# A change to a kernel

A Trainium2 kernel in raw Bass. Each change is traced through the code before it is run; then its result is given, and at the end why.

## The inputs

From the reference program:

~~~python
kernel_name = 'mk_gnn_preln_d1_gnn_r8_7db78e'
~~~

The reference program's inputs, by name, type and shape:

~~~text
x: float32 [6250, 64]
src: int32 [200000]
dst: int32 [200000]
edge_attr_64: float32 [200000, 64]
L0_gnn_Wq: float32 [3, 64, 64]
L0_gnn_bq: float32 [3, 64]
L0_gnn_Wk: float32 [3, 64, 64]
L0_gnn_bk: float32 [3, 64]
L0_gnn_Wv: float32 [3, 64, 64]
L0_gnn_bv: float32 [3, 64]
L0_gnn_We: float32 [3, 64, 64]
L0_gnn_Ws: float32 [3, 64, 64]
L0_gnn_bs: float32 [3, 64]
L0_gnn_ln_gamma: float32 [2, 64]
L0_gnn_ln_beta: float32 [2, 64]
~~~

## The kernel

This version passes the check below. Parts that the changes do not touch are left out, as marked.

~~~python
from contextlib import ExitStack
import numpy as np
import concourse.bass as bass
from concourse import mybir
F32 = mybir.dt.float32
I32 = mybir.dt.int32
ALU = mybir.AluOpType
ACT = mybir.ActivationFunctionType
AX = mybir.AxisListType.X
N, E, D, LAYERS = 6250, 200000, 64, 3
P = 128
EPS = 1e-5
BLOCKS = -(-N // P)
# ... lines 14 to 25 stand in the diff
NG = 7
GROUPS = BLOCKS // NG
# ... lines 28 to 35 stand in the diff
            return ctx.enter_context(nc.sbuf_tensor(name, shape, dt))
        def sem(name):
            return ctx.enter_context(nc.semaphore(name))
        iota_i = sb("iota_i", [P, STEPS], I32)
        iota_row = sb("iota_row", [P, STEPS])
# ... lines 41 to 103 stand in the diff
        work = sb("work", [P, BLOCKS, D])
        stat = sb("stat", [P, BLOCKS])
        spread = sb("spread", [P, BLOCKS])
        deviation = sb("deviation", [P, BLOCKS])
        inverse = sb("inverse", [P, BLOCKS])
# ... lines 109 to 116 stand in the diff
        wk_sb = sb("wk_sb", [D, ZW])
        wv_sb = sb("wv_sb", [2 * D, D])
        ws_sb = sb("ws_sb", [HW, D])
        wqk = sb("wqk", [D + 1, ZW])
        gamma_sb = sb("gamma_sb", [P, D])
        beta_sb = sb("beta_sb", [P, D])
        bank = [ctx.enter_context(nc.psum_tensor(f"bank{i}", [P, 512], F32)) for i in range(8)]
        dst_row, alpha_row = bank[0], bank[1]
# ... lines 125 to 168 stand in the diff
                sp.dma_start(wk_sb[:, :], w_keys[bass.ds(l, 1), :, :].rearrange("o a b -> (o a) b")).then_inc(weights_in, 16)
            def load_out_weights(l):
                sp.dma_start(wv_sb[:, :], w_values[bass.ds(l, 1), :, :].rearrange("o a b -> (o a) b")).then_inc(s_w, 16)
                sp.dma_start(ws_sb[:, :], w_skip[bass.ds(l, 1), :, :].rearrange("o a b -> (o a) b")).then_inc(s_w, 16)
            def load_norm(l):
                sp.dma_start(gamma_sb[:, :], gamma[bass.ds(l, 1), :].partition_broadcast(P)).then_inc(s_norm, 16)
                sp.dma_start(beta_sb[:, :], beta[bass.ds(l, 1), :].partition_broadcast(P)).then_inc(s_norm, 16)
            def store_h(l):
                sp.wait_ge(h_ready, l + 1)
                sp.dma_start(node_view(h_table), hx[:, :, 0:D]).then_inc(h_stored, 16)
                sp.wait_ge(qq_ready, (l + 1) * GROUPS)
# ... lines 180 to 215 stand in the diff
                load_out_weights(l)
                load_norm(l)
                sp.wait_ge(wqk_ready, l + 1)
                sp.sem_inc(passed_sp, 1)
                load_weights(l + 1)
                edge_phase(l)
# ... lines 222 to 224 left out
            sp.wait_ge(out_ready, 1)
            whole = N // P
            sp.dma_start(out[0:whole * P, :].rearrange("(b p) d -> p b d", p=P), work[:, 0:whole, :]).then_inc(s_out, 16)
            sp.dma_start(out[whole * P:N, :], work[0:N - whole * P, whole, :]).then_inc(s_out, 16)
            sp.wait_ge(s_out, 32)
        @block.gpsimd
# ... lines 231 to 253 stand in the diff
            return t.rearrange("p (o d) -> p o d", o=1).broadcast_to([P, BLOCKS, t.shape[1]])
        @block.vector
        def _(dve):
            V = nc.vector
            def chain(name, base=0):
                n = [0]
                def step(instruction):
                    n[0] += 1
# ... lines 262 to 337 stand in the diff
                did(V.tensor_scalar(spread[:, :], stat[:, :], 1.0 / D, None, ALU.mult))
                did(V.tensor_tensor(work[:, :, :], src, spread_over(spread[:, :], D), ALU.subtract))
                did(V.tensor_tensor(new[:, :, :], work[:, :, :], work[:, :, :], ALU.mult))
                did(V.tensor_reduce(stat[:, :], new[:, :, :], AX, ALU.add))
                V.tensor_scalar(spread[:, :], stat[:, :], 1.0 / D, EPS, ALU.mult, ALU.add).then_inc(variance_ready, 1)
                dve.wait_ge(deviation_ready, n + 1)
# ... lines 344 to 353 left out
                return finish
            def keep_qq(n):
                with dve.Fori(0, GROUPS) as g:
                    dve.wait_ge(qq_done, n * GROUPS + g + 1)
                    for k, i in enumerate(range(0, NG, 3)):
                        m = min(3, NG - i)
# ... lines 360 to 384 stand in the diff
                dve.wait_ge(barred_ready, g + 1)
                dve.wait_ge(alpha_row_ready, g + 1)
                dve.sem_inc(passed_dve, 1)
                V.tensor_tensor_reduce(masked[:, u % 2, :], alpha_row[:, 0:C], barred[:, u % 2, :], 1.0, LOW, ALU.add, ALU.max,
                                       max_step[:, u:u + 1]).then_inc(max_step_ready, 1)
                dve.wait_ge(less_before_ready, g + 1)
# ... lines 391 to 430 stand in the diff
                V.reciprocal(inverse[:, :], stat[:, :]).then_inc(weights_ready, 1)
                dve.wait_ge(weights_ready, l + 1)
                dve.sem_inc(passed_dve, 1)
                with dve.Fori(0, GROUPS) as g:
                    V.tensor_tensor(mean_g[:, :, :], u_all[:, bass.ds(g * NG, NG), 0:2 * D],
                                    spread_over(inverse[:, bass.ds(g * NG, NG)], 2 * D), ALU.mult).then_inc(mean_ready, 1)
# ... lines 437 to 452 left out
            did = chain(last_dve)
# ... lines 454 to 462 left out
        def _(act):
            A = nc.scalar
            def barred_of(g, u):
                act.wait_ge(at_node_ready, g + 1)
                A.activation(barred[:, u % 2, :], at_node[:, u % 2, :], ACT.Copy, bias=LOW, scale=-LOW)\
                    .then_inc(barred_ready, 1)
            def step(g, u, ahead=True):
                act.wait_ge(less_now_ready, g + 2)
                A.activation(prob_row[:, u % 2, :], masked[:, u % 2, :], ACT.Exp, bias=less_now[:, u:u + 1])\
                    .then_inc(prob_row_ready, 1)
# ... lines 473 to 490 stand in the diff
                A.activation(wqk[:, :], bank[7][0:D + 1, 0:ZW], ACT.Copy, scale=float(D) ** -0.5).then_inc(wqk_ready, 1)
                with act.Fori(0, GROUPS) as g:
                    A.activation(hx_g[:, :, 0:D + 1], hx[:, bass.ds(g * NG, NG), 0:D + 1], ACT.Copy).then_inc(hx_g_ready, 1)
                    act.wait_ge(qt_done, n * GROUPS + g + 1)
                    A.activation(ht[0:D + 1, 0:4, :], bank[0][0:D + 1, :].rearrange("p (i n) -> p i n", n=P), ACT.Copy)
                    A.activation(ht[0:D + 1, 4:NG, :], bank[1][0:D + 1, 0:(NG - 4) * P].rearrange("p (i n) -> p i n", n=P),
# ... lines 497 to 519 left out
            outputs(LAYERS - 1)
            act.wait_ge(shifted_ready, 1)
            A.activation(exps[:, :, :], work[:, :, :], ACT.Exp).then_inc(exp_ready, 1)
            act.wait_ge(sum_ready, 1)
            A.activation(deviation[:, :], spread[:, :], ACT.Ln).then_inc(log_ready, 1)
# ... lines 525 to 595 stand in the diff
                pe.wait_ge(wqk_ready, n + 1)
                pe.sem_inc(passed_pe, 1)
                with pe.Fori(0, GROUPS) as g:
                    pe.wait_ge(hx_g_ready, n * GROUPS + g + 1)
                    for i in range(NG):
                        last = T.transpose(bank[i // 4][0:D + 1, (i % 4) * P:(i % 4 + 1) * P],
# ... lines 602 to 604 left out
                    for i in range(NG):
                        last = product(bank[2 + i // 3][:, (i % 3) * ZW:(i % 3 + 1) * ZW], ht[0:D + 1, i, :], wqk[:, :])
                    last.then_inc(qq_done, 1)
                    pe.wait_ge(qq_ready, n * GROUPS + g + 1)
            def outputs(l):
                pe.wait_ge(s_w, (l + 1) * 32)
                pe.sem_inc(passed_pe, 1)
                with pe.Fori(0, GROUPS) as g:
                    pe.wait_ge(mean_ready, l * GROUPS + g + 1)
                    for i in range(NG):
                        last = T.transpose(bank[i // 4][:, (i % 4) * P:(i % 4 + 1) * P],
# ... lines 616 to 618 left out
                    for i in range(NG):
                        last = T.transpose(bank[2 + i // 4][0:HW, (i % 4) * P:(i % 4 + 1) * P],
# ... lines 621 to 624 left out
                    for i in range(NG):
                        product(bank[4][:, i * D:(i + 1) * D], zt[:, i, :], wv_sb[:, :], True, False)
                        last = product(bank[4][:, i * D:(i + 1) * D], ht[:, i, :], ws_sb[:, :], False, True)
# ... lines 628 to 636 left out
def kernel(x, src, dst, edge_attr_64, L0_gnn_Wq, L0_gnn_bq, L0_gnn_Wk, L0_gnn_bk, L0_gnn_Wv, L0_gnn_bv, L0_gnn_We,
# ... lines 638 to 641 left out
    src, dst, edge_attr = np.asarray(src), np.asarray(dst), np.asarray(edge_attr_64)
    wq, wk, wv, we, ws = map(np.asarray, (L0_gnn_Wq, L0_gnn_Wk, L0_gnn_Wv, L0_gnn_We, L0_gnn_Ws))
    bq, bk, bv, bs = (np.asarray(b)[:, None, :] for b in (L0_gnn_bq, L0_gnn_bk, L0_gnn_bv, L0_gnn_bs))
    def turned(a):
        return a.transpose(0, 2, 1)
    dst_padded = np.concatenate([dst, np.full(EPAD - E, FAR, dst.dtype)])
# ... lines 648 to 655 stand in the diff
        "w_values": np.concatenate([wv, we], axis=1),
        "w_skip": np.concatenate([ws, bs, bv], axis=1),
        "gamma": np.asarray(L0_gnn_ln_gamma),
        "beta": np.asarray(L0_gnn_ln_beta),
    }
# ... lines 661 to 665 left out
~~~

## The check

Each version is built for the chip and then run in the instruction-level simulator with its race detector on. The run must end, and the outputs must be finite and agree with the reference within bounds. A version can fail by a data race, a semaphore race, a deadlock, NaN or inf, wrong values, a read of memory that it has not written, or a refusal by the build. The simulator fills memory that was never written with NaN and refuses most reads of bytes that still belong to an earlier tile. The race detector takes semaphore waits and drains, with what follows from them, as order. Queue order serves between TensorE's matmuls and transposes, except in the row-tile case below; on another engine it does not order a compute instruction's write after an earlier compute instruction's read, whatever the distance. It also counts as data races, when nothing orders them, two engines on one PSUM bank and 32-partition quadrant, reads included; two matmuls from different row tiles of one tiling mode into one bank and quadrant; and two Pool instructions in which different Q7 cores both read or both write the same 16 partitions, the cores being counted from each operand's start partition. A wait on an engine's compute instruction covers its earlier compute instructions. Most reads of SBUF or PSUM bytes last written under another tensor's name are refused, padding included.

## Change 1, to the kernel above

~~~diff
--- before.py
+++ after.py
@@ -14,12 +14,17 @@
 NPAD = BLOCKS * P
 TILES = 4
 C = TILES * P
-LOG_C = C.bit_length() - 1
-SLOTS = 4
-STEPS = -(-(E // C + BLOCKS) // SLOTS) * SLOTS
-ROUNDS = STEPS // SLOTS
-SAMPLE = 32
-EPAD = P * BLOCKS * SAMPLE
+CHUNKS = 392
+SLOTS = 8
+ROUNDS = CHUNKS // SLOTS
+EPAD = CHUNKS * C
+ROWS = EPAD // P
+ROW_BLOCKS = -(-ROWS // P)
+CHUNK_BLOCKS = -(-CHUNKS // P)
+ROW_GROUPS = -(-ROW_BLOCKS // 4)
+STEPS = CHUNKS + BLOCKS - 1
+BODY = 4
+LATE = 4
 FAR = 1 << 20
 ZW = 2 * D + 1
 HW = D + 2
@@ -28,8 +33,8 @@
 LOW = -1e30
 NORM_OPS, MEAN_OPS = 7, 1
 LOWER = -1e35
-assert EPAD >= E + C and GROUPS * NG == BLOCKS
-def program(nc, x, ends, dst_rows, edge_attr, wq_t, w_keys, w_values, w_skip, gamma, beta, out):
+assert EPAD >= E and CHUNKS % SLOTS == 0 and STEPS % BODY == 0 and GROUPS * NG == BLOCKS
+def program(nc, x, src_rows, dst_rows, dst_last, edge_attr, wq_t, w_keys, w_values, w_skip, gamma, beta, out):
     h_table = nc.dram_tensor("h_table", (NPAD, D), F32).ap()
     with ExitStack() as ctx:
         def sb(name, shape, dt=F32):
@@ -41,63 +46,36 @@
         iota_pi = sb("iota_pi", [P, 1], I32)
         iota_p = sb("iota_p", [P, 1])
         ident = sb("ident", [P, P])
-        ones = sb("ones", [P, 1])
-        dst_all = sb("dst_all", [P, BLOCKS * SAMPLE], I32)
-        below = sb("below", [P, BLOCKS + 1, BLOCKS])
-        limits = sb("limits", [P, BLOCKS + 1])
-        limit_p = sb("limit_p", [P, 1])
-        coarse = sb("coarse", [P, BLOCKS + 1])
-        row_f = sb("row_f", [P, 1])
-        row_i = sb("row_i", [P, 1], I32)
-        window = sb("window", [P, SAMPLE], I32)
-        fine = sb("fine", [P, SAMPLE])
-        fine_n = sb("fine_n", [P, 1])
-        start_col = sb("start_col", [P, 1])
-        shift_a = sb("shift_a", [P, P])
-        shift_b = sb("shift_b", [P, P])
-        next_less = sb("next_less", [P, P])
-        less_prev = sb("less_prev", [P, P])
-        earlier = sb("earlier", [P, P])
-        n_edges = sb("n_edges", [P, 1])
-        end_col = sb("end_col", [P, 1])
-        end_step = sb("end_step", [P, 1])
-        n_i = sb("n_i", [P, 1], I32)
-        n_shifted = sb("n_shifted", [P, 1], I32)
-        n_steps = sb("n_steps", [P, 1])
-        first_step = sb("first_step", [P, 1])
-        base = sb("base", [P, 1])
-        base_step = sb("base_step", [P, 1])
-        begun = sb("begun", [P, STEPS])
-        left_f = sb("left_f", [1, STEPS])
-        left_i = sb("left_i", [1, STEPS], I32)
-        left_t = sb("left_t", [1, STEPS], I32)
-        left_n = sb("left_n", [1, STEPS])
-        step_tiles = sb("step_tiles", [1, STEPS], I32)
-        is_later = sb("is_later", [P, P])
-        at_f = sb("at_f", [1, STEPS])
-        at_c = sb("at_c", [1, STEPS])
-        step_edge = sb("step_edge", [1, STEPS], I32)
-        step_block = sb("step_block", [1, STEPS], I32)
+        rows_f = sb("rows_f", [P, 2, ROW_BLOCKS, P])
+        dst_f = sb("dst_f", [P, ROW_BLOCKS * P])
+        src_i = sb("src_i", [P, ROW_BLOCKS * P], I32)
+        last_i = sb("last_i", [P, CHUNK_BLOCKS], I32)
+        last_b = sb("last_b", [P, CHUNK_BLOCKS], I32)
+        last_f = sb("last_f", [P, CHUNK_BLOCKS])
+        chunk_i = sb("chunk_i", [P, CHUNK_BLOCKS], I32)
+        chunk_f = sb("chunk_f", [P, CHUNK_BLOCKS])
+        steps_to = sb("steps_to", [P, CHUNK_BLOCKS])
+        ones_pp = sb("ones_pp", [P, P])
+        at_chunk = sb("at_chunk", [P, STEPS])
+        step_chunk = sb("step_chunk", [1, STEPS], I32)
+        chunk_steps = sb("chunk_steps", [1, CHUNK_BLOCKS * P], I32)
         node_0 = sb("node_0", [P, STEPS])
         same = sb("same", [P, STEPS])
         cap = sb("cap", [P, STEPS])
-        pair = sb("pair", [P, SLOTS, TILES * 2], I32)
+        index = sb("index", [P, SLOTS, TILES], I32)
         z = sb("z", [P, SLOTS, TILES, ZW])
-        instead = sb("instead", [1, SLOTS * TILES], I32)
-        qq = sb("qq", [P, SLOTS, ZW])
-        rel = sb("rel", [P, SLOTS, TILES])
-        alpha = sb("alpha", [P, SLOTS, TILES])
+        rel = sb("rel", [P, BODY, TILES])
+        alpha = sb("alpha", [P, BODY, TILES])
         at_node = sb("at_node", [P, 2, C])
         barred = sb("barred", [P, 2, C])
         masked = sb("masked", [P, 2, C])
         prob_row = sb("prob_row", [P, 2, C])
         weigh = sb("weigh", [P, 2, TILES, P])
         scratch_z = sb("scratch_z", [P, TILES, ZW])
-        less_before = sb("less_before", [P, SLOTS])
-        max_step = sb("max_step", [P, SLOTS])
-        less_now = sb("less_now", [P, SLOTS])
-        rescale = sb("rescale", [P, SLOTS])
-        total = sb("total", [P, SLOTS, ZW])
+        less_before = sb("less_before", [P, BODY])
+        max_step = sb("max_step", [P, BODY])
+        less_now = sb("less_now", [P, BODY])
+        rescale = sb("rescale", [P, BODY])
         x_in = sb("x_in", [P, BLOCKS, D])
         hx = sb("hx", [P, BLOCKS, HW])
         new = sb("new", [P, BLOCKS, D])
@@ -109,8 +87,11 @@
         u_all = sb("u_all", [P, BLOCKS, ZW])
         mean_g = sb("mean_g", [P, NG, 2 * D])
         hx_g = sb("hx_g", [P, NG, HW])
-        exps = sb("exps", [P, BLOCKS, D])
+        exps = u_all[:, :, 0:D]
         qq_all = sb("qq_all", [P, BLOCKS, ZW])
+        rows_i = qq_all[:, :, :].rearrange("p b d -> p (b d)")[:, 0:2 * ROW_BLOCKS * P].bitcast(I32)\
+            .rearrange("p (k b e) -> p k b e", k=2, e=P)
+        over = work[:, :, :].rearrange("p b d -> p (b d)")[:, 0:CHUNK_BLOCKS * STEPS].rearrange("p (k s) -> p k s", s=STEPS)
         zt = sb("zt", [P, NG, P])
         ht = sb("ht", [HW, NG, P])
         wq_sb = sb("wq_sb", [D, D + 1])
@@ -125,44 +106,51 @@
         q_edge = [bank[2], bank[3]]
         sums = bank[4]
         weigh_t = bank[5]
-        s_x, s_dst, s_w, s_norm, weights_in = map(sem, (
-            "s_x", "s_dst", "s_w", "s_norm", "weights_in"))
-        s_iota, prep_dve, prep_dve2, coarse_ready, pe_prep = map(sem, (
-            "s_iota", "prep_dve", "prep_dve2", "coarse_ready", "pe_prep"))
-        row_ready, s_window, start_ready, n_steps_ready, base_ready = map(sem, (
-            "row_ready", "s_window", "start_ready", "n_steps_ready", "base_ready"))
-        begun_ready, base_step_ready, s_table, rel_ready, dst_row_ready = map(sem, (
-            "begun_ready", "base_step_ready", "s_table", "rel_ready", "dst_row_ready"))
-        at_node_ready, barred_ready, q_edge_ready, alpha_ready, alpha_row_ready = map(sem, (
-            "at_node_ready", "barred_ready", "q_edge_ready", "alpha_ready", "alpha_row_ready"))
-        max_step_ready, less_before_ready, less_now_ready, prob_row_ready, weigh_t_ready = map(sem, (
-            "max_step_ready", "less_before_ready", "less_now_ready", "prob_row_ready", "weigh_t_ready"))
-        tiles_ready, end_ready, end_step_ready, rescale_ready, weigh_ready = map(sem, (
-            "tiles_ready", "end_ready", "end_step_ready", "rescale_ready", "weigh_ready"))
-        sums_ready, total_ready, total_kept, norm_dve, variance_ready = map(sem, (
-            "sums_ready", "total_ready", "total_kept", "norm_dve", "variance_ready"))
-        deviation_ready, h_ready, h_stored, wqk_done, wqk_ready = map(sem, (
-            "deviation_ready", "h_ready", "h_stored", "wqk_done", "wqk_ready"))
-        qt_done, qt_ready, qq_done, qq_ready, mean_dve = map(sem, (
-            "qt_done", "qt_ready", "qq_done", "qq_ready", "mean_dve"))
-        mean_ready, weights_ready, hx_g_ready, hx_h_ready, zt_done = map(sem, (
-            "mean_ready", "weights_ready", "hx_g_ready", "hx_h_ready", "zt_done"))
-        zt_ready, ht_done, ht_ready, new_done, new_ready = map(sem, (
-            "zt_ready", "ht_done", "ht_ready", "new_done", "new_ready"))
-        last_dve, shifted_ready, exp_ready, sum_ready, log_ready = map(sem, (
-            "last_dve", "shifted_ready", "exp_ready", "sum_ready", "log_ready"))
-        out_ready, s_out = map(sem, (
-            "out_ready", "s_out"))
-        pair_loaded = [sem(f"pair_loaded{u}") for u in range(SLOTS)]
+        s_x, s_rows, s_last, rows_ready, rows_turned = map(sem, (
+            "s_x", "s_rows", "s_last", "rows_ready", "rows_turned"))
+        rows_kept, over_ready, steps_turned, table_dve, index_ready = map(sem, (
+            "rows_kept", "over_ready", "steps_turned", "table_dve", "index_ready"))
+        slot_free, chunk_ready, s_w, s_norm, weights_in = map(sem, (
+            "slot_free", "chunk_ready", "s_w", "s_norm", "weights_in"))
+        s_iota, prep_dve, pe_prep, s_table, rel_ready = map(sem, (
+            "s_iota", "prep_dve", "pe_prep", "s_table", "rel_ready"))
+        dst_row_ready, at_node_ready, barred_ready, q_edge_ready, alpha_ready = map(sem, (
+            "dst_row_ready", "at_node_ready", "barred_ready", "q_edge_ready", "alpha_ready"))
+        alpha_row_ready, max_step_ready, less_before_ready, less_now_ready, prob_row_ready = map(sem, (
+            "alpha_row_ready", "max_step_ready", "less_before_ready", "less_now_ready", "prob_row_ready"))
+        weigh_t_ready, rescale_ready, weigh_ready, sums_ready, total_ready = map(sem, (
+            "weigh_t_ready", "rescale_ready", "weigh_ready", "sums_ready", "total_ready"))
+        norm_dve, variance_ready, deviation_ready, h_ready, h_stored = map(sem, (
+            "norm_dve", "variance_ready", "deviation_ready", "h_ready", "h_stored"))
+        wqk_done, wqk_ready, qt_done, qt_ready, qq_done = map(sem, (
+            "wqk_done", "wqk_ready", "qt_done", "qt_ready", "qq_done"))
+        qq_ready, mean_dve, mean_ready, weights_ready, hx_g_ready = map(sem, (
+            "qq_ready", "mean_dve", "mean_ready", "weights_ready", "hx_g_ready"))
+        hx_h_ready, zt_done, zt_ready, ht_done, ht_ready = map(sem, (
+            "hx_h_ready", "zt_done", "zt_ready", "ht_done", "ht_ready"))
+        new_done, new_ready, last_dve, shifted_ready, exp_ready = map(sem, (
+            "new_done", "new_ready", "last_dve", "shifted_ready", "exp_ready"))
+        sum_ready, log_ready, out_ready, s_out = map(sem, (
+            "sum_ready", "log_ready", "out_ready", "s_out"))
         edge_loaded = [sem(f"edge_loaded{u}") for u in range(SLOTS)]
         h_loaded = [sem(f"h_loaded{u}") for u in range(SLOTS)]
         passed_sp, passed_pool, passed_dve, passed_pe = map(sem, ("passed_sp", "passed_pool", "passed_dve", "passed_pe"))
         block = ctx.enter_context(nc.Block())
+        def block_of(s, c):
+            return (s - c).with_bounds(min_val=0, max_val=BLOCKS - 1)
         def node_view(t):
             return t.rearrange("(b p) d -> p b d", p=P)
         @block.sync
         def _(sp):
-            sp.dma_start(dst_all[:, :], dst_rows.rearrange("(p k) c -> p (k c)", p=P)).then_inc(s_dst, 16)
+            whole = ROWS // P
+            for k, rows in enumerate((dst_rows, src_rows)):
+                sp.dma_start(rows_i[:, k, 0:whole, :], rows[0:whole * P, :].rearrange("(b p) e -> p b e", p=P)).then_inc(s_rows, 16)
+                sp.dma_start(rows_i[0:ROWS - whole * P, k, whole, :], rows[whole * P:ROWS, :]).then_inc(s_rows, 16)
+            whole = CHUNKS // P
+            sp.wait_ge(s_last, 1)
+            sp.dma_start(last_i[:, 0:whole], dst_last[0:whole * P, :].rearrange("(k p) o -> p (k o)", p=P),
+                         allow_slow_non_contiguous=True).then_inc(s_last, 16)
+            sp.dma_start(last_i[0:CHUNKS - whole * P, whole:whole + 1], dst_last[whole * P:CHUNKS, :]).then_inc(s_last, 16)
             sp.dma_start(x_in[:, :, :], node_view(x)).then_inc(s_x, 16)
             def load_weights(l):
                 sp.dma_start(wq_sb[:, :], wq_t[bass.ds(l, 1), :, :].rearrange("o a b -> (o a) b")).then_inc(weights_in, 16)
@@ -180,36 +168,31 @@
                 sp.sem_inc(passed_sp, 1)
                 sp.wait_ge(h_stored, (l + 1) * 16)
                 sp.sem_inc(passed_sp, 1)
-            def load_step(s, u):
-                at = sp.value_load(step_edge[0:1, bass.ds(s, 1)], min_val=0, max_val=E)
-                b = sp.value_load(step_block[0:1, bass.ds(s, 1)], min_val=0, max_val=BLOCKS - 1)
-                sp.dma_start(pair[:, u, :].rearrange("p (k o) -> p k o", o=2), ends[bass.ds(at, C), :].rearrange("(k p) o -> p k o", p=P))\
-                    .then_inc(pair_loaded[u], 16)
-                sp.dma_start(z[:, u, :, D:2 * D], edge_attr[bass.ds(at, C), :].rearrange("(k p) d -> p k d", p=P))\
+            def load_chunk(l, c, u):
+                sp.sem_inc(slot_free, 1)
+                sp.dma_start(z[:, u, :, D:2 * D], edge_attr[bass.ds(c * C, C), :].rearrange("(k p) d -> p k d", p=P))\
                     .then_inc(edge_loaded[u], 16)
-                sp.dma_start(qq[:, u, :], qq_all[:, bass.ds(b, 1), :].rearrange("p o d -> p (o d)"))\
-                    .then_inc(edge_loaded[u], 16)
-            def keep_total(l, s, u):
-                b = sp.value_load(step_block[0:1, bass.ds(s, 1)], min_val=0, max_val=BLOCKS - 1)
-                sp.wait_ge(total_ready, l * STEPS + s + 2)
-                sp.wait_ge(total_kept, (l * STEPS + s + SLOTS) * 16)
-                sp.dma_start(u_all[:, bass.ds(b, 1), :].rearrange("p o d -> p (o d)"), total[:, u, :])\
-                    .then_inc(total_kept, 16)
+            def tell_chunk(n, u):
+                sp.wait_ge(edge_loaded[u], n * 16)
+                sp.sem_inc(passed_sp, 1)
+                sp.wait_ge(h_loaded[u], n * 16 * TILES)
+                sp.sem_inc(chunk_ready, 1)
             def edge_phase(l):
                 for u in range(SLOTS):
-                    load_step(u, u)
+                    load_chunk(l, u, u)
+                    if u >= LATE:
+                        tell_chunk(l * ROUNDS + 1, u - LATE)
                 with sp.Fori(0, ROUNDS - 1) as r:
                     for u in range(SLOTS):
-                        s = r * SLOTS + u
-                        keep_total(l, s, u)
-                        load_step(s + SLOTS, u)
-                for u in range(SLOTS):
-                    s = STEPS - SLOTS + u
-                    keep_total(l, s, u)
+                        c = r * SLOTS + u
+                        steps = sp.value_load(chunk_steps[0:1, bass.ds(c, 1)], min_val=1, max_val=STEPS)
+                        sp.wait_ge(sums_ready, l * STEPS + steps)
+                        load_chunk(l, c + SLOTS, u)
+                        late = u + SLOTS - LATE
+                        tell_chunk(l * ROUNDS + r + 1 + late // SLOTS, late % SLOTS)
+                for u in range(SLOTS - LATE, SLOTS):
+                    tell_chunk((l + 1) * ROUNDS, u)
             load_weights(0)
-            sp.wait_ge(total_ready, 1)
-            for u in range(SLOTS):
-                sp.dma_start(u_all[:, u, :], total[:, u, :]).then_inc(total_kept, 16)
             sp.wait_ge(s_table, 1)
             store_h(0)
             with sp.Fori(0, LAYERS - 1) as l:
@@ -231,23 +214,26 @@
         def _(pool):
             pool.iota(iota_i[:, :], [[1, STEPS]], base=0, channel_multiplier=0).then_inc(s_iota, 1)
             pool.iota(iota_pi[:, :], [[0, 1]], base=0, channel_multiplier=1).then_inc(s_iota, 1)
-            pool.wait_ge(row_ready, 1)
-            pool.indirect_dma_start(window[0:BLOCKS + 1, :], None, dst_rows[:, :],
-                                    bass.IndirectOffsetOnAxis(ap=row_i[0:BLOCKS + 1, 0:1], axis=0)).then_inc(s_window, 16)
-            pool.wait_ge(tiles_ready, 1)
-            with pool.Fori(0, LAYERS) as l, pool.Fori(0, ROUNDS) as r:
-                for u in range(SLOTS):
-                    pool.wait_ge(pair_loaded[u], (l * ROUNDS + r + 1) * 16)
-                    pool.sem_inc(passed_pool, 1)
-                    tiles = pool.value_load(step_tiles[0:1, bass.ds(r * SLOTS + u, 1)], min_val=0, max_val=TILES)
-                    for j in range(TILES):
-                        with pool.If(tiles > j):
+            pool.iota(chunk_i[:, :], [[P, CHUNK_BLOCKS]], base=0, channel_multiplier=1).then_inc(s_iota, 1)
+            pool.wait_ge(rows_kept, 2 * ROW_GROUPS)
+            def index_of(c, u):
+                pool.tensor_copy(index[:, u, :], src_i[:, bass.ds(c * TILES, TILES)]).then_inc(index_ready, 1)
+            with pool.Fori(0, LAYERS) as l:
+                index_of(0, 0)
+                with pool.Fori(0, ROUNDS) as r:
+                    for u in range(SLOTS):
+                        c = r * SLOTS + u
+                        pool.wait_ge(index_ready, l * (CHUNKS + 1) + c + 1)
+                        pool.wait_ge(slot_free, l * CHUNKS + c + 1)
+                        pool.sem_inc(passed_pool, 1)
+                        for j in range(TILES):
                             pool.indirect_dma_start(z[:, u, j, 0:D], None, h_table[:, :],
-                                                    bass.IndirectOffsetOnAxis(ap=pair[:, u, 2 * j:2 * j + 1], axis=0))\
+                                                    bass.IndirectOffsetOnAxis(ap=index[:, u, j:j + 1], axis=0))\
                                 .then_inc(h_loaded[u], 16)
-                        with pool.Else():
-                            pool.dma_start(instead[0:1, u * TILES + j:u * TILES + j + 1], pair[0:1, u, 0:1])\
-                                .then_inc(h_loaded[u], 16)
+                            if j == 0:
+                                index_of(c + 1, (u + 1) % SLOTS)
+                pool.wait_ge(index_ready, (l + 1) * (CHUNKS + 1))
+                pool.sem_inc(passed_pool, 1)
         def spread_over(t, n):
             return t.rearrange("p (b o) -> p b o", o=1).broadcast_to([t.shape[0], t.shape[1], n])
         def per_block(t):
@@ -262,76 +248,46 @@
                     instruction.then_inc(name, 1)
                     dve.wait_ge(name, base + n[0])
                 return step
-            B1 = BLOCKS + 1
             did = chain(prep_dve)
-            V.memset(z[:, :, :, :], 1.0)
+            V.memset(last_i[:, :], FAR).then_inc(s_last, 1)
+            V.memset(z[:, :, :, 2 * D:ZW], 1.0)
             V.memset(hx[:, :, D:HW], 1.0)
-            V.memset(total[:, :, :], 0.0).then_inc(total_ready, 1)
+            V.memset(u_all[:, :, :], 0.0).then_inc(total_ready, 1)
             V.memset(less_now[:, :], -LOW).then_inc(less_now_ready, 1)
-            V.memset(ones[:, :], 1.0)
-            dve.wait_ge(s_iota, 2)
+            V.memset(ones_pp[:, :], 1.0)
+            dve.wait_ge(s_iota, 3)
             V.tensor_copy(iota_row[:, :], iota_i[:, :])
+            V.tensor_copy(chunk_f[:, :], chunk_i[:, :])
             did(V.tensor_copy(iota_p[:, :], iota_pi[:, :]))
-            V.tensor_scalar(limits[:, :], iota_row[:, 0:B1], float(P), None, ALU.mult)
-            V.tensor_scalar(limit_p[:, :], iota_p[:, :], float(P), None, ALU.mult)
-            V.tensor_scalar(shift_a[:, :], iota_row[:, 0:P], 1.0, None, ALU.add)
-            V.tensor_scalar(shift_b[:, :], iota_row[:, 0:P], -1.0, None, ALU.add)
-            V.tensor_scalar(earlier[:, :], iota_row[:, 0:P], iota_p[:, 0:1], None, ALU.is_gt)
-            did(V.tensor_scalar(ident[:, :], iota_row[:, 0:P], iota_p[:, 0:1], None, ALU.is_equal))
-            V.tensor_scalar(next_less[:, :], shift_a[:, :], iota_p[:, 0:1], None, ALU.is_equal)
-            V.tensor_scalar(less_prev[:, :], shift_b[:, :], iota_p[:, 0:1], None, ALU.is_equal)
-            did(V.tensor_scalar(is_later[:, :], iota_p[:, 0:1].broadcast_to([P, P]), 0.0, float(P), ALU.is_gt, ALU.mult))
-            V.tensor_tensor(next_less[:, :], next_less[:, :], ident[:, :], ALU.subtract)
-            V.tensor_tensor(less_prev[:, :], ident[:, :], less_prev[:, :], ALU.subtract)
-            dve.wait_ge(s_dst, 16)
-            samples = dst_all[:, :].rearrange("p (m c) -> p c m", c=SAMPLE)[:, 0:1, :]
-            did(V.tensor_tensor(below[:, :, :], samples.broadcast_to([P, B1, BLOCKS]),
-                                spread_over(limits[:, :], BLOCKS), ALU.is_lt))
-            V.tensor_reduce(coarse[:, :], below[:, :, :], AX, ALU.add).then_inc(coarse_ready, 1)
-            dve.wait_ge(pe_prep, 1)
-            did(V.tensor_scalar(row_f[0:B1, :], bank[0][0:B1, 0:1], -1.0, 0.0, ALU.add, ALU.max))
-            V.tensor_copy(row_i[0:B1, :], row_f[0:B1, :]).then_inc(row_ready, 1)
-            dve.wait_ge(s_window, 16)
-            did(V.tensor_scalar(fine[0:B1, :], window[0:B1, :], limit_p[0:B1, 0:1], None, ALU.is_lt))
-            did(V.tensor_reduce(fine_n[0:B1, :], fine[0:B1, :], AX, ALU.add))
-            V.scalar_tensor_tensor(start_col[0:B1, :], row_f[0:B1, :], float(SAMPLE), fine_n[0:B1, :],
-                                   ALU.mult, ALU.add).then_inc(start_ready, 1)
-            dve.wait_ge(pe_prep, 2)
-            did(V.tensor_scalar(n_edges[0:BLOCKS, :], bank[1][0:BLOCKS, 0:1], float(C - 1), None, ALU.add))
-            did(V.tensor_copy(n_i[0:BLOCKS, :], n_edges[0:BLOCKS, :]))
-            did(V.tensor_scalar(n_shifted[0:BLOCKS, :], n_i[0:BLOCKS, :], LOG_C, None, ALU.arith_shift_right))
-            V.tensor_scalar(n_steps[0:BLOCKS, :], n_shifted[0:BLOCKS, :], 1.0, None, ALU.max).then_inc(n_steps_ready, 1)
-            dve.wait_ge(pe_prep, 3)
-            did(V.tensor_copy(first_step[0:BLOCKS, :], bank[2][0:BLOCKS, 0:1]))
-            V.scalar_tensor_tensor(base[0:BLOCKS, :], first_step[0:BLOCKS, :], -float(C), start_col[0:BLOCKS, :],
-                                   ALU.mult, ALU.add).then_inc(base_ready, 1)
-            V.tensor_tensor(end_col[0:BLOCKS, :], n_edges[0:BLOCKS, :], start_col[0:BLOCKS, :], ALU.add).then_inc(end_ready, 1)
-            V.tensor_scalar(begun[0:BLOCKS, :], iota_row[0:BLOCKS, :], first_step[0:BLOCKS, 0:1], None,
-                            ALU.is_ge).then_inc(begun_ready, 1)
-            dve.wait_ge(pe_prep, 4)
-            V.tensor_copy(base_step[0:BLOCKS, :], bank[3][0:BLOCKS, 0:1]).then_inc(base_step_ready, 1)
-            V.tensor_scalar(at_c[:, :], iota_row[0:1, :], float(C), None, ALU.mult).then_inc(prep_dve2, 1)
-            dve.wait_ge(pe_prep, 5)
-            V.tensor_copy(end_step[0:BLOCKS, :], bank[6][0:BLOCKS, 0:1]).then_inc(end_step_ready, 1)
-            dve.wait_ge(pe_prep, 6)
-            dve.wait_ge(prep_dve2, 1)
-            did(V.tensor_tensor(at_f[:, :], bank[4][0:1, 0:STEPS], at_c[:, :], ALU.add))
-            did(V.tensor_scalar(at_c[:, :], at_f[:, :], float(E), None, ALU.min))
-            V.tensor_copy(step_edge[:, :], at_c[:, :])
-            dve.wait_ge(pe_prep, 7)
-            did(V.tensor_copy(node_0[:, :], bank[5][:, 0:STEPS]))
-            did(V.tensor_scalar(at_f[:, :], node_0[0:1, :], 1.0 / P, None, ALU.mult))
-            V.tensor_copy(step_block[:, :], at_f[:, :]).then_inc(s_table, 1)
+            V.tensor_scalar(ident[:, :], iota_row[:, 0:P], iota_p[:, 0:1], None, ALU.is_equal)
+            whole = ROWS // P
+            dve.wait_ge(s_rows, 64)
+            V.memset(rows_f[:, :, whole, :], 0.0).then_inc(table_dve, 1)
+            V.tensor_copy(rows_f[:, :, 0:whole, :], rows_i[:, :, 0:whole, :])
+            dve.wait_ge(table_dve, 1)
+            V.tensor_copy(rows_f[0:ROWS - whole * P, :, whole, :], rows_i[0:ROWS - whole * P, :, whole, :]).then_inc(rows_ready, 1)
+            dve.wait_ge(s_last, 33)
+            did(V.tensor_scalar(last_b[:, :], last_i[:, :], P.bit_length() - 1, None, ALU.arith_shift_right))
+            did(V.tensor_scalar(last_f[:, :], last_b[:, :], float(BLOCKS - 1), 1.0, ALU.min, ALU.add))
+            did(V.tensor_tensor(steps_to[:, :], last_f[:, :], chunk_f[:, :], ALU.add))
+            for k in range(CHUNK_BLOCKS):
+                last = V.tensor_scalar(over[:, k, :], iota_row[:, :], steps_to[:, k:k + 1], None, ALU.is_ge)
+            last.then_inc(over_ready, 1)
+            dve.wait_ge(steps_turned, 1)
+            did(V.tensor_copy(at_chunk[:, :], bank[7][:, 0:STEPS]))
+            V.tensor_copy(step_chunk[:, :], at_chunk[0:1, :])
+            V.tensor_copy(chunk_steps[:, :], bank[6][0:1, 0:CHUNK_BLOCKS * P]).then_inc(s_table, 1)
+            did(V.tensor_tensor(same[:, :], iota_row[:, :], at_chunk[:, :], ALU.subtract))
+            did(V.tensor_scalar(node_0[:, :], same[:, :], float(P), None, ALU.mult))
             did(V.tensor_tensor(same[:, 1:STEPS], node_0[:, 1:STEPS], node_0[:, 0:STEPS - 1], ALU.is_equal))
             V.memset(cap[:, 0:1], -LOWER)
             did(V.tensor_scalar(cap[:, 1:STEPS], same[:, 1:STEPS], 2 * LOWER, -LOWER, ALU.mult, ALU.add))
-            dve.wait_ge(pe_prep, 8)
-            did(V.tensor_tensor(left_f[:, :], bank[6][0:1, 0:STEPS], at_c[:, :], ALU.subtract))
-            did(V.tensor_scalar(left_n[:, :], left_f[:, :], float(P - C), None, ALU.add))
-            did(V.tensor_copy(left_i[:, :], left_n[:, :]))
-            did(V.tensor_scalar(left_t[:, :], left_i[:, :], P.bit_length() - 1, None, ALU.arith_shift_right))
-            did(V.tensor_scalar(left_f[:, :], left_t[:, :], 0.0, float(TILES), ALU.max, ALU.min))
-            V.tensor_copy(step_tiles[:, :], left_f[:, :]).then_inc(tiles_ready, 1)
+            for k, kept in enumerate((dst_f, src_i)):
+                for b in range(ROW_GROUPS):
+                    m = min(4, ROW_BLOCKS - 4 * b) * P
+                    dve.wait_ge(rows_turned, k * ROW_GROUPS + b + 1)
+                    V.tensor_copy(kept[:, 4 * b * P:4 * b * P + m], bank[b % 4][:, 0:m]).then_inc(rows_kept, 1)
+            dve.wait_ge(rows_kept, 2 * ROW_GROUPS)
             def norm(n, norms_done, src, finish):
                 did = chain(norm_dve, norms_done)
                 did(V.tensor_reduce(stat[:, :], src, AX, ALU.add))
@@ -360,25 +316,27 @@
                         last = V.tensor_copy(qq_all[:, bass.ds(g * NG + i, m), :],
                                              bank[2 + k][:, 0:m * ZW].rearrange("p (i d) -> p i d", i=m))
                     last.then_inc(qq_ready, 1)
-            def rel_of(l, r, s, u):
-                dve.wait_ge(pair_loaded[u], (l * ROUNDS + r + 1) * 16)
-                dst = pair[:, u, :].rearrange("p (j c) -> p j c", c=2)[:, :, 1]
-                V.tensor_scalar(rel[:, u, :], dst, node_0[:, bass.ds(s, 1)], None, ALU.subtract).then_inc(rel_ready, 1)
+            def chunk_of(s):
+                return dve.value_load(step_chunk[0:1, bass.ds(s, 1)], min_val=0, max_val=CHUNKS - 1)
+            def rel_of(s, u, c):
+                V.tensor_scalar(rel[:, u, :], dst_f[:, bass.ds(c * TILES, TILES)], node_0[:, bass.ds(s, 1)], None,
+                                ALU.subtract).then_inc(rel_ready, 1)
             def at_node_of(l, s, u):
                 dve.wait_ge(dst_row_ready, l * STEPS + s + 1)
                 V.tensor_scalar(at_node[:, u % 2, :], dst_row[:, 0:C], iota_p[:, 0:1], None, ALU.is_equal)\
                     .then_inc(at_node_ready, 1)
-            def alpha_of(l, r, s, u):
-                dve.wait_ge(edge_loaded[u], (l * ROUNDS + r + 1) * 32)
-                dve.wait_ge(h_loaded[u], (l * ROUNDS + r + 1) * 16 * TILES)
+            def alpha_of(l, s, u, c):
+                dve.wait_ge(chunk_ready, l * CHUNKS + c + 1)
+                slot = c % SLOTS
                 for j in range(TILES):
                     if j % 2 == 0:
                         dve.wait_ge(q_edge_ready, (l * STEPS + s) * TILES + j + 2)
-                    last = V.tensor_tensor_reduce(scratch_z[:, j, :], q_edge[j // 2][:, (j % 2) * 256:(j % 2) * 256 + ZW], z[:, u, j, :],
-                                                  1.0, 0.0, ALU.mult, ALU.add, alpha[:, u, j:j + 1])
+                    last = V.scalar_tensor_tensor(scratch_z[:, j, :], q_edge[j // 2][:, (j % 2) * 256:(j % 2) * 256 + ZW], 1.0,
+                                                  z[:, bass.ds(slot, 1), j, :].rearrange("p o d -> p (o d)"),
+                                                  ALU.mult, ALU.mult, accum_out=alpha[:, u, j:j + 1])
                 last.then_inc(alpha_ready, 1)
             def maximum_of(l, s, u):
-                g, before = l * STEPS + s, (u - 1) % SLOTS
+                g, before = l * STEPS + s, (u - 1) % BODY
                 dve.wait_ge(less_now_ready, g + 1)
                 V.tensor_scalar(less_before[:, u:u + 1], less_now[:, before:before + 1], cap[:, bass.ds(s, 1)], None, ALU.max)\
                     .then_inc(less_before_ready, 1)
@@ -391,40 +349,45 @@
                 dve.wait_ge(max_step_ready, g + 1)
                 V.scalar_tensor_tensor(less_now[:, u:u + 1], max_step[:, u:u + 1], -1.0, less_before[:, u:u + 1],
                                        ALU.mult, ALU.min).then_inc(less_now_ready, 1)
-            def total_of(l, s, u):
+            def total_of(l, s, u, c):
                 g = l * STEPS + s
-                dve.wait_ge(total_kept, (g + 1) * 16)
+                b = block_of(s, c)
+                block_sums = u_all[:, bass.ds(b, 1), :].rearrange("p o d -> p (o d)")
                 dve.wait_ge(rescale_ready, g + 1)
                 dve.wait_ge(total_ready, g + 1)
                 dve.wait_ge(sums_ready, g + 1)
-                V.scalar_tensor_tensor(total[:, u, :], total[:, (u - 1) % SLOTS, :], rescale[:, u:u + 1], sums[:, 0:ZW],
+                dve.sem_inc(passed_dve, 1)
+                V.scalar_tensor_tensor(block_sums, block_sums, rescale[:, u:u + 1], sums[:, 0:ZW],
                                        ALU.mult, ALU.add).then_inc(total_ready, 1)
-            def step(l, r, s, u, rel2=True, ahead=True, total1=True):
-                v, w = (u + 1) % SLOTS, (u + 2) % SLOTS
+            def step(l, s, u, chunk, rel2=True, ahead=True, total1=True):
                 if rel2:
-                    rel_of(l, r + (u + 2) // SLOTS, s + 2, w)
+                    rel_of(s + 2, (u + 2) % BODY, chunk[2])
                 maximum_of(l, s, u)
                 if ahead:
-                    at_node_of(l, s + 1, v)
+                    at_node_of(l, s + 1, (u + 1) % BODY)
                 if total1:
-                    total_of(l, s - 1, (u - 1) % SLOTS)
+                    total_of(l, s - 1, (u - 1) % BODY, chunk[-1])
                 if ahead:
-                    alpha_of(l, r + (u + 1) // SLOTS, s + 1, v)
+                    alpha_of(l, s + 1, (u + 1) % BODY, chunk[1])
             def edge_phase(l):
-                rel_of(l, 0, 0, 0)
-                rel_of(l, 0, 1, 1)
+                chunk = {i: chunk_of(i) for i in (0, 1, 2)}
+                rel_of(0, 0, chunk[0])
+                rel_of(1, 1, chunk[1])
                 at_node_of(l, 0, 0)
-                alpha_of(l, 0, 0, 0)
-                step(l, 0, 0, 0, total1=False)
-                with dve.Fori(0, ROUNDS - 1) as r:
-                    for i in range(1, SLOTS + 1):
-                        step(l, r + i // SLOTS, r * SLOTS + i, i % SLOTS)
-                for u in range(1, SLOTS):
-                    step(l, ROUNDS - 1, STEPS - SLOTS + u, u, rel2=u < SLOTS - 2, ahead=u < SLOTS - 1)
-                total_of(l, STEPS - 1, SLOTS - 1)
+                alpha_of(l, 0, 0, chunk[0])
+                step(l, 0, 0, chunk, total1=False)
+                with dve.Fori(0, STEPS // BODY - 1) as r:
+                    for i in range(1, BODY + 1):
+                        s = r * BODY + i
+                        step(l, s, i % BODY, {i: chunk_of(s + i) for i in (-1, 1, 2)})
+                for u in range(1, BODY):
+                    s = STEPS - BODY + u
+                    near = {i: chunk_of(s + i) for i in (-1, 1, 2) if s + i < STEPS}
+                    step(l, s, u, near, rel2=u < BODY - 2, ahead=u < BODY - 1)
+                total_of(l, STEPS - 1, BODY - 1, chunk_of(STEPS - 1))
             def outputs(l):
                 did = chain(mean_dve, l * MEAN_OPS)
-                dve.wait_ge(total_kept, ((l + 1) * STEPS + SLOTS) * 16)
+                dve.wait_ge(total_ready, (l + 1) * STEPS + 1)
                 weight = u_all[:, :, 2 * D:ZW].rearrange("p b o -> p (b o)")
                 V.tensor_scalar(hx[:, :, D + 1:HW].rearrange("p b o -> p (b o)"), weight, 0.0, None, ALU.is_gt)
                 did(V.tensor_scalar(stat[:, :], weight, 1e-30, None, ALU.max))
@@ -473,18 +436,18 @@
                 A.activation(rescale[:, u:u + 1], less_before[:, u:u + 1], ACT.Exp, bias=less_now[:, u:u + 1], scale=-1.0)\
                     .then_inc(rescale_ready, 1)
                 if ahead:
-                    barred_of(g + 1, (u + 1) % SLOTS)
+                    barred_of(g + 1, (u + 1) % BODY)
                 act.wait_ge(weigh_t_ready, g + 1)
                 A.activation(weigh[:, u % 2, :, :], weigh_t[:, 0:C].rearrange("p (j n) -> p j n", n=P), ACT.Copy)\
                     .then_inc(weigh_ready, 1)
             def edge_phase(l):
                 barred_of(l * STEPS, 0)
                 step(l * STEPS, 0)
-                with act.Fori(0, ROUNDS - 1) as r:
-                    for i in range(1, SLOTS + 1):
-                        step(l * STEPS + r * SLOTS + i, i % SLOTS)
-                for u in range(1, SLOTS):
-                    step(l * STEPS + STEPS - SLOTS + u, u, u < SLOTS - 1)
+                with act.Fori(0, STEPS // BODY - 1) as r:
+                    for i in range(1, BODY + 1):
+                        step(l * STEPS + r * BODY + i, i % BODY)
+                for u in range(1, BODY):
+                    step(l * STEPS + STEPS - BODY + u, u, u < BODY - 1)
             def make_qq(n):
                 act.wait_ge(h_ready, n + 1)
                 act.wait_ge(wqk_done, n + 1)
@@ -525,71 +488,77 @@
         @block.tensor
         def _(pe):
             T = nc.tensor
-            B1 = BLOCKS + 1
             def product(out, left, right, start=True, stop=True):
                 return T.matmul(out, left, right, start=start, stop=stop)
-            pe.wait_ge(coarse_ready, 1)
-            product(bank[0][0:B1, 0:1], coarse[:, :], ones[:, :]).then_inc(pe_prep, 1)
-            pe.wait_ge(start_ready, 1)
-            product(bank[1][0:BLOCKS, 0:1], next_less[0:B1, 0:BLOCKS], start_col[0:B1, :]).then_inc(pe_prep, 1)
-            pe.wait_ge(n_steps_ready, 1)
-            product(bank[2][0:BLOCKS, 0:1], earlier[0:BLOCKS, 0:BLOCKS], n_steps[0:BLOCKS, :]).then_inc(pe_prep, 1)
-            pe.wait_ge(base_ready, 1)
-            product(bank[3][0:BLOCKS, 0:1], less_prev[0:BLOCKS, 0:BLOCKS], base[0:BLOCKS, :]).then_inc(pe_prep, 1)
-            pe.wait_ge(end_ready, 1)
-            product(bank[6][0:BLOCKS, 0:1], less_prev[0:BLOCKS, 0:BLOCKS], end_col[0:BLOCKS, :]).then_inc(pe_prep, 1)
-            pe.wait_ge(base_step_ready, 1)
-            pe.wait_ge(begun_ready, 1)
-            product(bank[4][0:1, 0:STEPS], base_step[0:BLOCKS, :], begun[0:BLOCKS, :]).then_inc(pe_prep, 1)
-            product(bank[5][:, 0:STEPS], is_later[0:BLOCKS, :], begun[0:BLOCKS, :]).then_inc(pe_prep, 1)
-            pe.wait_ge(end_step_ready, 1)
-            product(bank[6][0:1, 0:STEPS], end_step[0:BLOCKS, :], begun[0:BLOCKS, :]).then_inc(pe_prep, 1)
+            pe.wait_ge(over_ready, 1)
+            for k in range(CHUNK_BLOCKS):
+                product(bank[6][0:1, k * P:(k + 1) * P], steps_to[:, k:k + 1], ident[:, :])
+            for k in range(CHUNK_BLOCKS):
+                last = product(bank[7][:, 0:STEPS], ones_pp[:, :], over[:, k, :], k == 0, k == CHUNK_BLOCKS - 1)
+            last.then_inc(steps_turned, 1)
+            for k in range(2):
+                for b in range(ROW_GROUPS):
+                    if k:
+                        pe.wait_ge(rows_kept, b + 1)
+                    for i in range(4 * b, min(4 * b + 4, ROW_BLOCKS)):
+                        last = T.transpose(bank[b % 4][:, (i % 4) * P:(i % 4 + 1) * P], rows_f[:, k, i, :], ident[:, :])
+                    last.then_inc(rows_turned, 1)
+            pe.wait_ge(rows_kept, 2 * ROW_GROUPS)
+            def chunk_of(s):
+                return pe.value_load(step_chunk[0:1, bass.ds(s, 1)], min_val=0, max_val=CHUNKS - 1)
             def dst_row_of(g, u):
                 pe.wait_ge(rel_ready, g + 1)
                 for j in range(TILES):
                     last = T.transpose(dst_row[:, j * P:(j + 1) * P], rel[:, u, j:j + 1].broadcast_to([P, P]), ident[:, :])
                 last.then_inc(dst_row_ready, 1)
-            def q_edge_of(l, r, g, u):
+            def q_edge_of(g, u, b):
                 pe.wait_ge(at_node_ready, g + 1)
-                pe.wait_ge(edge_loaded[u], (l * ROUNDS + r + 1) * 32)
+                pe.sem_inc(passed_pe, 1)
                 for j in range(TILES):
-                    product(q_edge[j // 2][:, (j % 2) * 256:(j % 2) * 256 + ZW],
-                            at_node[:, u % 2, j * P:(j + 1) * P], qq[:, u, :]).then_inc(q_edge_ready, 1)
+                    product(q_edge[j // 2][:, (j % 2) * 256:(j % 2) * 256 + ZW], at_node[:, u % 2, j * P:(j + 1) * P],
+                            qq_all[:, bass.ds(b, 1), :].rearrange("p o d -> p (o d)")).then_inc(q_edge_ready, 1)
             def alpha_row_of(g, u):
                 pe.wait_ge(alpha_ready, g + 1)
                 for j in range(TILES):
                     last = T.transpose(alpha_row[:, j * P:(j + 1) * P], alpha[:, u, j:j + 1].broadcast_to([P, P]), ident[:, :])
                 last.then_inc(alpha_row_ready, 1)
-            def sums_of(g, u):
+            def sums_of(g, u, c):
                 pe.wait_ge(weigh_ready, g + 1)
+                slot = c % SLOTS
                 for j in range(TILES):
-                    last = product(sums[:, 0:ZW], weigh[:, u % 2, j, :], z[:, u, j, :], j == 0, j == TILES - 1)
+                    last = product(sums[:, 0:ZW], weigh[:, u % 2, j, :],
+                                   z[:, bass.ds(slot, 1), j, :].rearrange("p o d -> p (o d)"), j == 0, j == TILES - 1)
                 last.then_inc(sums_ready, 1)
-            def step(l, r, s, u, dst_row2=True, ahead=True, sums1=True):
+            def step(l, s, u, chunk, dst_row2=True, ahead=True, sums1=True):
                 g = l * STEPS + s
                 alpha_row_of(g, u)
                 if sums1:
-                    sums_of(g - 1, (u - 1) % SLOTS)
+                    sums_of(g - 1, (u - 1) % BODY, chunk[-1])
                 if ahead:
-                    q_edge_of(l, r + (u + 1) // SLOTS, g + 1, (u + 1) % SLOTS)
+                    q_edge_of(g + 1, (u + 1) % BODY, block_of(s + 1, chunk[1]))
                 pe.wait_ge(prob_row_ready, g + 1)
                 for j in range(TILES):
                     last = T.transpose(weigh_t[:, j * P:(j + 1) * P], prob_row[:, u % 2, j * P:(j + 1) * P], ident[:, :])
                 last.then_inc(weigh_t_ready, 1)
                 if dst_row2:
-                    dst_row_of(g + 2, (u + 2) % SLOTS)
+                    dst_row_of(g + 2, (u + 2) % BODY)
             def edge_phase(l):
+                chunk = {i: chunk_of(i) for i in (0, 1)}
                 dst_row_of(l * STEPS, 0)
-                q_edge_of(l, 0, l * STEPS, 0)
+                q_edge_of(l * STEPS, 0, 0)
                 dst_row_of(l * STEPS + 1, 1)
-                step(l, 0, 0, 0, sums1=False)
-                with pe.Fori(0, ROUNDS - 1) as r:
-                    for i in range(1, SLOTS + 1):
-                        step(l, r + i // SLOTS, r * SLOTS + i, i % SLOTS)
-                for u in range(1, SLOTS):
-                    step(l, ROUNDS - 1, STEPS - SLOTS + u, u, dst_row2=u < SLOTS - 2, ahead=u < SLOTS - 1)
+                step(l, 0, 0, chunk, sums1=False)
+                with pe.Fori(0, STEPS // BODY - 1) as r:
+                    for i in range(1, BODY + 1):
+                        s = r * BODY + i
+                        step(l, s, i % BODY, {i: chunk_of(s + i) for i in (-1, 1)})
+                for u in range(1, BODY):
+                    s = STEPS - BODY + u
+                    step(l, s, u, {i: chunk_of(s + i) for i in (-1, 1) if s + i < STEPS}, dst_row2=u < BODY - 2, ahead=u < BODY - 1)
+                chunk = chunk_of(STEPS - 1)
                 pe.wait_ge(total_ready, (l + 1) * STEPS)
-                sums_of(l * STEPS + STEPS - 1, SLOTS - 1)
+                pe.sem_inc(passed_pe, 1)
+                sums_of(l * STEPS + STEPS - 1, BODY - 1, chunk)
             def make_qq(n):
                 pe.wait_ge(weights_in, (n + 1) * 32)
                 product(bank[7][0:D + 1, 0:ZW], wq_sb[:, :], wk_sb[:, :]).then_inc(wqk_done, 1)
@@ -648,8 +617,9 @@
     src_padded = np.concatenate([src, np.zeros(EPAD - E, src.dtype)])
     laid = {
         "x": np.concatenate([np.asarray(x), np.zeros((NPAD - N, D), np.float32)]),
-        "ends": np.stack([src_padded, dst_padded], axis=1),
-        "dst_rows": dst_padded.reshape(-1, SAMPLE),
+        "src_rows": src_padded.reshape(ROWS, P),
+        "dst_rows": dst_padded.reshape(ROWS, P),
+        "dst_last": dst_padded[C - 1::C, None],
         "edge_attr": np.concatenate([edge_attr, np.zeros((EPAD - E, D), np.float32)]),
         "wq_t": np.concatenate([turned(wq), turned(bq)], axis=2),
         "w_keys": np.concatenate([turned(wk), turned(we), turned(bk)], axis=2),
~~~

### Trace

1. Hunks, in order.
 - Constants: CHUNKS=392, SLOTS=8, ROUNDS=49, EPAD=200704, ROWS=1568, ROW_BLOCKS=13, CHUNK_BLOCKS=4, ROW_GROUPS=4, STEPS=440, BODY=4, LATE=4.
 - Buffers: the search tables go. `rows_f`, `dst_f`, `src_i`, `last_*`, `steps_to`, `over`, `step_chunk`, `chunk_steps`, `index` come; `z` has 8 slots; `qq`, `total`, `pair` go.
 - Aliases: `exps` on `u_all`, `rows_i` on `qq_all`, `over` on `work`.
 - Semaphores: `slot_free`, `chunk_ready`, `index_ready`, `rows_kept`, `steps_turned` and others are new; `total_kept` goes.
 - SP: row loads, `load_chunk`, `tell_chunk`. Pool: index copies and unconditional gathers.
 - DVE: new prep, `chunk_of`, accumulating `scalar_tensor_tensor`, sums straight into `u_all`.
 - ACT: SLOTS becomes BODY. PE: new prep, dynamic `qq_all` and `z` operands. Host: `src_rows`, `dst_rows`, `dst_last`.

2. Shapes. 200704 ≥ 200000, 392 % 8 = 0, 440 % 4 = 0, so the assert holds. `rows_i` takes 3328 of the 6321 words of `qq_all`; `over` takes 1760 of 3136 in `work`. `bank[7][:, 0:STEPS]` is 440 ≤ 512 columns, `bank[6]` exactly 512. The printed large buffers sum to about 199,000 bytes against roughly 212,992 usable, a margin above 5 KiB.

3. Row loads. Four DMAs give 64, matching `dve.wait_ge(s_rows, 64)`. Block 12 holds only 32 rows; are the rest of `rows_i` read? DVE reads blocks 0:12 and partitions 0:32 of block 12; the rest of `rows_f` is memset, and `table_dve` separates that memset from the overlay. `s_last`: the memset gives 1, SP waits for it, two DMAs bring 33, the value waited for.

4. Step table. `steps_to[c] = c + min(last_block,48) + 1`. Chunks 390 and 391 end in FAR, 2^20>>7=8192, clamped: 439 and 440. Entries 392..511 keep FAR and give at least 441, so none counts below step 440. Step 439 yields chunk 391, block 48. Step 0 yields chunk 0. At s = steps_to(c-1), s-c = last_block(c-1), where chunk c must begin. Block or chunk advances at each step, and both stay in bounds. Destinations are sorted, as the old boundary search also required.

5. PE prep. `over_ready` follows `ident`, `ones_pp`, `steps_to` and `rows_f` on DVE, so one wait covers all. Four starts into bank 6 clear bits, not data (the Trainium skill's PSUM page), and nothing accumulates there. Could the transposes meet DVE in a bank? The table reads banks 6 and 7 while PE writes 0..3; for k=1, `pe.wait_ge(rows_kept, b + 1)` comes before bank b is rewritten. DVE waits for `rows_turned` 1..8. Bank 7's reuse in `make_qq` follows `rows_kept` 8.

6. DVE prep chain. `at_chunk`, `same`, `node_0` each sit in `did`, so each reader finds a completed write. `step_chunk` precedes the `rows_kept` increments waited for by both DVE and PE; `chunk_steps` carries `s_table`, which SP awaits. `work` is rewritten by norm only after `steps_turned`; `qq_all` only after `qq_done`, far behind DVE's row copies.

7. Slot traffic. Prologue: chunks 0..7 loaded, 0..3 told. Round 0, u=0: `steps` for chunk 0, wait on sums, load 8, tell 4. Is `tell_chunk` numbering right? u=3 gives late=7, n=r+1; u=4 gives late=8, n=r+2, slot 0, which is chunk 8's second use. Last round r=47, u=7: wait for chunk 383, load 391, tell 387; the tail tells 388..391. Each semaphore's next DMA is issued after its former count was awaited, so counts of 16 and 64 cannot mix uses.

8. Can it deadlock? Telling c needs the sums of c-4. PE does `sums_of(g-1)` after `alpha_row_of(g)`, which needs at most one chunk more, c-3, already told or covered by the prologue. Gathers need only `slot_free` and `index_ready`. The circle stays open.

9. WAR on `z`. SP waits `sums_ready, l*STEPS + steps`, so PE has finished that chunk's last step; the sums of a step follow its alpha through `alpha_ready`, ACT and `weigh_ready`, so DVE's read is covered too. Pool's gather follows via `slot_free`.

10. `index` slots. `index_of(c + 1)` overwrites the slot of chunk c-7. It is issued after `slot_free` c+1, and SP before that told c-5 (prologue: load 7 follows tells 0..2, so chunk 0 is done before `index_of(8)`). Count per layer is 393, matching `l * (CHUNKS + 1)`. At c=391 the source is columns 1568..1571, inside 1664 and zero-filled by the memset of `rows_f`. Next layer's slot 0 copy follows `(l+1)*(CHUNKS+1)`.

11. `u_all`. The memset makes `total_ready` 1; step g waits for g+1 and leaves g+2, so each read-modify-write is ordered. `outputs` waits for 440(l+1)+1. Stale sums of the previous layer are multiplied by rescale 0, from cap 1e35, and are finite. Is bank 4 overwritten early? `sums_of(g-1)` follows alpha(g), which DVE issues after total(g-2). At the end PE waits for `(l+1)*STEPS`, exactly total 438.

12. Bank 0: `dst_row_of(g+2)` follows `q_edge_of(g+1)`, which waited for `at_node_ready` g+2. Banks 2,3: q_edge(g+1) follows `alpha_ready` for g. The removed `edge_loaded` wait on PE guarded `qq`, now `qq_all`, ordered by `qq_ready`. The `z` operand in `sums_of` is ordered by step 9's chain from `chunk_ready`.

13. Loops. Steady s = 1..436, tail 437..439. rel at s+2 reaches 439 at s=437; `near` then holds -1,1,2. ACT and PE run the same counts.

14. Values. A FAR or foreign edge gives at_node 0, bar -1e30. A node absent from its first chunk gets weight 1 temporarily, and rescale erases it once a real edge appears, the same arithmetic as formerly. `z`'s ones column is memset; columns 0:128 are always loaded since no gather is skipped.

15. Operands. The `scalar_tensor_tensor` has one PSUM and one SBUF tensor, legal. Is its `accum_out` an additive sum? The Trainium skill does not say for this instruction; nor does it settle `c % SLOTS` bounds or register demand. `exps` is written by ACT after `shifted_ready`, behind all reads of `u_all`.

16. Weighing: no printed line yields a fault. The riskiest new access is the Pool overwrite of `index`, closed by `pool.wait_ge(slot_free, ...)` behind SP's `h_loaded` wait. Residual risk lies in the builder's handling of dynamic slots and the accumulator. The forecast is a pass.

Verdict before the run: it passes the check (chance of passing: 77 in 100).

### Result

The version passed the check.

## Why change 1 passed

A near version failed with a data race:

~~~text
RaceCondition: Single-core race (core 0)
WRITE(index) without proper synchronization with prior op READ(index) that updates h_loaded0 to 16, but this WRITE only waited on h_loaded0 >= 0.
Prior Instruction I-831 :  PL DMACopy out=[dt.float32@z_set:[[4128, 128], [1, 64]]] in=[dt.float32@h_table_set:[[64, 6272], [1, 64]], dt.int32@index_set:[[32, 128], [1, 1]], R[Pool_last_index_829]] queue=qPoolDynamic mode=Copy oob_is_err=True cce_op=AluOpType.bypass single_packet=False ant_dge_precooked=False  update:S[h_loaded0]+=16
Current Instruction I-804 :  PL TensorCopy out=[dt.int32@index_set:[[32, 128], [1, 32]]] in=[dt.int32@src_i_set:R[Pool_tmp_811][[1664, 128], [1, 32]]]  update:S[index_ready]++1
~~~

From that version to this one (the hunks that bear on the fault; one other is left out):

~~~diff
--- before.py
+++ after.py
@@ -181,6 +181,6 @@
                 for u in range(SLOTS):
                     load_chunk(l, u, u)
-                for u in range(SLOTS - LATE):
-                    tell_chunk(l * ROUNDS + 1, u)
+                    if u >= LATE:
+                        tell_chunk(l * ROUNDS + 1, u - LATE)
                 with sp.Fori(0, ROUNDS - 1) as r:
                     for u in range(SLOTS):
@@ -217,16 +217,22 @@
             pool.iota(chunk_i[:, :], [[P, CHUNK_BLOCKS]], base=0, channel_multiplier=1).then_inc(s_iota, 1)
             pool.wait_ge(rows_kept, 2 * ROW_GROUPS)
-            with pool.Fori(0, LAYERS) as l, pool.Fori(0, ROUNDS) as r:
-                pool.tensor_copy(index[:, :, :], src_i[:, bass.ds(r * SLOTS * TILES, SLOTS * TILES)]
-                                 .rearrange("p (u j) -> p u j", u=SLOTS)).then_inc(index_ready, 1)
-                pool.wait_ge(index_ready, l * ROUNDS + r + 1)
+            def index_of(c, u):
+                pool.tensor_copy(index[:, u, :], src_i[:, bass.ds(c * TILES, TILES)]).then_inc(index_ready, 1)
+            with pool.Fori(0, LAYERS) as l:
+                index_of(0, 0)
+                with pool.Fori(0, ROUNDS) as r:
+                    for u in range(SLOTS):
+                        c = r * SLOTS + u
+                        pool.wait_ge(index_ready, l * (CHUNKS + 1) + c + 1)
+                        pool.wait_ge(slot_free, l * CHUNKS + c + 1)
+                        pool.sem_inc(passed_pool, 1)
+                        for j in range(TILES):
+                            pool.indirect_dma_start(z[:, u, j, 0:D], None, h_table[:, :],
+                                                    bass.IndirectOffsetOnAxis(ap=index[:, u, j:j + 1], axis=0))\
+                                .then_inc(h_loaded[u], 16)
+                            if j == 0:
+                                index_of(c + 1, (u + 1) % SLOTS)
+                pool.wait_ge(index_ready, (l + 1) * (CHUNKS + 1))
                 pool.sem_inc(passed_pool, 1)
-                for u in range(SLOTS):
-                    pool.wait_ge(slot_free, l * CHUNKS + r * SLOTS + u + 1)
-                    pool.sem_inc(passed_pool, 1)
-                    for j in range(TILES):
-                        pool.indirect_dma_start(z[:, u, j, 0:D], None, h_table[:, :],
-                                                bass.IndirectOffsetOnAxis(ap=index[:, u, j:j + 1], axis=0))\
-                            .then_inc(h_loaded[u], 16)
         def spread_over(t, n):
             return t.rearrange("p (b o) -> p b o", o=1).broadcast_to([t.shape[0], t.shape[1], n])
~~~

The place most exposed is Pool's overwrite of `index` by `index_of(c + 1, (u + 1) % SLOTS)`. It reuses the offsets of chunk c-7, which that chunk's four gathers read asynchronously.

Pool first passes `pool.wait_ge(slot_free, l * CHUNKS + c + 1)`. SP raises that count in `load_chunk` for chunk c, by then having told c-5 after `sp.wait_ge(h_loaded[u], n * 16 * TILES)`. In the prologue, `if u >= LATE` puts the telling of chunks 0 to 2 before load 7, so chunk 0's gathers are complete before chunk 8's offsets replace them. The order is thus carried from gather completion through SP to Pool.

The near version copied all 32 offsets once per round, and the message shows that 32-element write against a gather reading `index`, with only `h_loaded0 >= 0` known. Before the second round's copy, Pool's last `slot_free` wait was for 8, and SP raised it to 8 before any tell. That is the likely pair. A later copy was open as well: `slot_free` 16 covers tells only up to chunk 10, leaving chunks 11 to 15.

The deciding rule, from the message: a compute instruction's write needs the completion of an earlier DMA that reads the same bytes. Issue on Pool's queue does not give it. The DMA page likewise makes the full semaphore increment the proof of completion.

The trace in hindsight. The forecast was right. Step 10 decided it: overwrite of chunk c-7, SP already at c-5, load 7 after tells 0 to 2. These counts recompute, as do 393 copies per layer and columns 1568 to 1571 of 1664.



The simulator pass settles step 15's doubts about the builder and simulator: `accum_out` gave usable sums, and dynamic slots from `c % SLOTS` and the registers were accepted. Their behaviour on the chip was not run. Step 15's order for `exps` partly rests on left-out lines around `shifted_ready`.

To carry over. When a small offset table for indirect DMAs is refilled slot by slot, find the wait that proves the old slot's gathers complete, and follow it through any relaying engine, in the prologue as well as the steady loop.
